# A change to a kernel

A Trainium2 kernel in raw Bass. Each change is traced through the code before it is run; then its result is given, and at the end why.

## The inputs

The reference program's inputs, by name, type and shape:

~~~text
x: float32 [625, 768]
src: int32 [10000]
dst: int32 [10000]
edge_type_4: int32 [10000]
L0_gnn_W1: float32 [4, 768, 768]
L0_gnn_root1: float32 [768, 768]
L0_gnn_b1: float32 [768]
L0_gnn_W2: float32 [4, 768, 768]
L0_gnn_root2: float32 [768, 768]
L0_gnn_b2: float32 [768]
L0_gnn_W3: float32 [4, 768, 768]
L0_gnn_root3: float32 [768, 768]
L0_gnn_b3: float32 [768]
L1_gnn_W1: float32 [768, 768]
L1_gnn_b1: float32 [768]
L1_gnn_W2: float32 [768, 768]
L1_gnn_b2: float32 [768]
L2_gnn_W1: float32 [768, 1024]
L2_gnn_a_src1: float32 [4, 256]
L2_gnn_a_dst1: float32 [4, 256]
L2_gnn_b1: float32 [1024]
L2_gnn_g1: float32 [1024]
L2_gnn_be1: float32 [1024]
L2_gnn_Wr1: float32 [768, 1024]
L2_gnn_br1: float32 [1024]
L2_gnn_W2: float32 [1024, 768]
L2_gnn_a_src2: float32 [1, 768]
L2_gnn_a_dst2: float32 [1, 768]
L2_gnn_b2: float32 [768]
L2_gnn_g2: float32 [768]
L2_gnn_be2: float32 [768]
L2_gnn_Wr2: float32 [1024, 768]
L2_gnn_br2: float32 [768]
L3_gnn_W1: float32 [768, 768]
L3_gnn_a_src1: float32 [8, 96]
L3_gnn_a_dst1: float32 [8, 96]
L3_gnn_b1: float32 [768]
L3_gnn_W2: float32 [768, 768]
L3_gnn_a_src2: float32 [1, 768]
L3_gnn_a_dst2: float32 [1, 768]
L3_gnn_b2: float32 [768]
~~~

## The kernel

This version passes the check below. Parts that the changes do not touch are left out, as marked.

~~~python
from contextlib import ExitStack
import concourse.bass as bass
from concourse import mybir
F32 = mybir.dt.float32
F32R = mybir.dt.float32r
BF16 = mybir.dt.bfloat16
FP16 = mybir.dt.float16
I32 = mybir.dt.int32
I16 = mybir.dt.int16
ALU = mybir.AluOpType
ACT = mybir.ActivationFunctionType
AX = mybir.AxisListType
# ... lines 13 to 16 left out
NB = N // BP
# ... lines 18 to 36 left out
HEADS3, C3 = 8, 96
# ... lines 38 to 56 left out
WPITCH = HW + 2 * HEADS3
# ... lines 58 to 63 left out
ACT_SPLITS = (BASE_L2 + WRING - 1) // WRING * WRING
AHEAD = WRING - 1
class Attention:
    def __init__(self, before, heads, c, k, pieces, residual, chunk, loops, events, kept):
        g = before
        self.index = g.index + 1 if g else 0
        self.heads, self.c, self.k, self.pieces, self.residual, self.chunk = heads, c, k, pieces, residual, chunk
        self.loops = loops
        self.w = c + 1
        self.by_head = not residual and heads > 1
        if self.by_head:
            self.tiles = [(h, b) for h in range(heads) for b in range(NB)]
        else:
            self.tiles = [(h, b) for b in range(NB) for h in range(heads)]
        if heads == 1:
            self.units = [(HW, HW + 1), (0, HW)] * NB
        elif residual:
            self.units = [(h * self.w, self.w) for h, b in self.tiles]
        else:
            self.units = [(h * self.w, self.w) for h in range(heads)]
        self.gemm0 = g.gemm0 + len(g.banks) if g else 0
        self.head0 = g.head0 + g.heads if g else 0
        self.tile0 = g.tile0 + len(g.tiles) if g else 0
        self.unit0 = g.unit0 + len(g.units) if g else 0
        n = len(pieces)
        if residual:
# ... lines 90 to 96 stand in the diff
        self.turn_banks = [5, 6, 7] if residual else [4, 5, 6, 7]
        self.parts = []
        for j in range(len(self.tiles)):
            for c in range(NB):
                if c == 0 or (j * NB + c) % 4 == 0:
                    self.parts.append([(j * NB + c) // 4, j, c, c + 1])
                else:
                    self.parts[-1][3] = c + 1
        self.turns = self.parts[-1][0] + 1
        self.part0 = g.part0 + len(g.parts) if g else 0
        self.turn0 = g.turn0 + g.turns if g else 0
        self.out_banks = 2 if self.by_head else 3 if residual else 4
        self.p_ring, self.g_ring = 4, 2
        self.source0 = (0 if g.index == 0 else g.source0 + len(g.tiles)) if g else 0
    def free_count(self, i):
        last = [j for j in range(i) if self.banks[j] == self.banks[i]]
        return self.gemm0 + last[-1] + 1 if last else 0
    def parts_of_tile(self, j):
        return self.part0 + max(i for i, p in enumerate(self.parts) if p[1] == j) + 1
    def parts_of_turn(self, v):
        return self.part0 + max(i for i, p in enumerate(self.parts) if p[0] == v) + 1
    def blocks_of_turn(self, v):
        return self.tile0 * NB + min(4 * (v + 1), len(self.tiles) * NB)
    def turns_within(self, tiles):
        return self.turns if tiles == len(self.tiles) else tiles * NB // 4
    def pair_bank(self, h):
        return 5 if self.residual else 4 if self.by_head else 2
    def out_bank(self, u):
# ... lines 125 to 131 stand in the diff
Q1 = Attention(Q0, 1, D, K8, PIECES, True, BASE_L2B, True, LONG_EVENTS, {})
Q2 = Attention(Q1, HEADS3, C3, KC, PIECES, False, BASE_L3, False, HEAD_EVENTS, {})
Q3 = Attention(Q2, 1, D, KC, PIECES, False, BASE_L3 + 2 * KC, False, PAIR_EVENTS, {})
LAYERS = (Q0, Q1, Q2, Q3)
A_ROWS = (("L2_gnn_a_src1", "L2_gnn_a_dst1"), ("L2_gnn_a_src2", "L2_gnn_a_dst2"),
          ("L3_gnn_a_src1", "L3_gnn_a_dst1"), ("L3_gnn_a_src2", "L3_gnn_a_dst2"))
PRE_RING = 4
def score_chunks():
    return [(i, p, k) for i, q in enumerate(LAYERS) for p in range(len(q.pieces)) for k in range(q.k)]
def score_slots():
    halves = [(1, 0, i) for i in range(H_UNITS)] + [(1, 1, i) for i in range(2 * NB, H_UNITS)]
    halves += [(2, 0, i) for i in range(1, H_UNITS)]
    chunks, table = list(range(len(PRE))), {}
    for at in halves:
        if chunks:
            n = 2 if PRE[chunks[0]][0] in (1, 3) else 1
            table[at], chunks = chunks[:n], chunks[n:]
    assert not chunks
    return table
PRE = score_chunks()
PRE_SLOTS = score_slots()
class Memory:
    def __init__(self, nc):
        base = (nc.sbuf_base + 63) // 64 * 64
        def at(name, shape, dt, offset):
            return nc.alloc_sbuf_tensor_at(name, shape, dt, offset=base + offset)
        self.ident = at("ident", [128, 128], F32, 0)
        self.ones = at("ones", [128, 16], F32, 512)
# ... lines 160 to 239 left out
        self.before = at("strictly_before", [128, BP], BF16, tail + 3072)
# ... lines 241 to 267 left out
        self.al_neg2 = at("al_src_slope_negative", [128, NB, HEADS3], F32, bias + 5056)
# ... lines 269 to 280 left out
        self.elu = at("elu_exp", [128, 2, NB, C3], F32, ah + 56416 + 8 * 4 * N)
# ... lines 282 to 291 left out
        self.al = at("al", [128, NB, 2 * HEADS3], F32, ah + 99008)
        (self.al_src2, self.al_max) = (at(n, [128, NB, HEADS3], F32, ah + 99008 + 320 + 160 * i) for i, n in enumerate(
            ("al_src_slope", "al_max")))
        self.row12 = at("row_steep_flat", [128, 2, NB, HEADS3], F32, bias + 8832)
        self.al_parts = at("al_parts", [128, NB * 2 * HEADS3], F32R, bias + 8832)
        self.row_sel = at("row_select", [128, HEADS3], F32R, bias + 9152)
        self.al_sum = at("al_sum", [128, NB, HEADS3], F32, ah + 99008 + 640)
        self.row1, self.row2 = self.row12[:, 0, :, :], self.row12[:, 1, :, :]
        self.al_steep = at("al_src_steep", [128, NB, HEADS3], F32, ah + 56416 + 23840)
        self.al_T = at("al_rows", [128, N], F32R, ah + 56416)
        def sums(name, i, offset):
            q = LAYERS[i]
            return at(name, [128, q.k, 2, q.heads], F32, offset)
# ... lines 305 to 315 left out
def program(nc, x, src, dst, etype, weights, rgcn_bias, gcn_bias, vec, out):
    ctx = ExitStack()
    with ctx:
        nc.disable_value_cache = True
        mem = Memory(nc)
# ... lines 321 to 466 left out
        gemm_read = sem("gemm_read")
# ... lines 468 to 532 left out
        def source_tile(q, h, k):
            i = h % 2 * NB + k
            return mem.more[0:BP, i, :] if q.by_head and i < 6 else mem.tiles[0:BP, i - 5 if q.by_head else 1 + k, :]
        def scored(q, h, k):
            return q.source0 + h * NB + k + 1
        def made_by_vector(q, h, k):
            return scored(q, h, k) - LATE * (h if q is Q2 else HEADS3 if q is Q3 else 0)
        def made_late(h, k):
            return LATE * h + k - (NB - LATE) + 1
        def apart(q, h):
            return q.by_head and h > 0
# ... lines 544 to 556 left out
        def half_bias(piece):
            return mem.par[1][0:BP, piece * HW:piece * HW + HW].rearrange("p (h c) -> p h c", c=C3)
# ... lines 559 to 568 left out
        LAST = HEADS3 - 1
        LATE = 3
# ... lines 571 to 574 left out
        def feat(q, m, h0=0, h1=None):
            v = mem.feat[0:BP, 0:NB * q.heads * q.w].rearrange("p (m h w) -> p m h w", m=NB, h=q.heads)
            return v[:, m, h0:q.heads if h1 is None else h1, 0:q.c]
        def feat_flat(q, m, a, e):
            v = mem.feat[0:BP, 0:NB * q.heads * q.w].rearrange("p (m n) -> p m n", m=NB)
            return v[:, m, a:e]
        def features_of(q, piece):
            a, width = piece
# ... lines 583 to 645 left out
        def _(pool):
# ... lines 647 to 660 left out
            nc.gpsimd.memset(mem.ones[:, :], 1.0)
# ... lines 662 to 755 left out
            def q0_residual(i):
                (a, width), m = Q0.pieces[i // NB], i % NB
                pool.wait_ge(gemm_read, Q0.gemm0 + NB * len(Q0.pieces) + i + 1)
# ... lines 759 to 762 left out
            split_to(Q0.chunk + 26)
            pool.wait_ge(params_loaded, 16 * 3)
            for i in range(NB * len(Q0.pieces)):
                if i == 10:
                    q0_gain(0)
                elif i == 13:
                    q0_gain(1)
                q0_residual(i)
                if i == 4:
                    split_to(Q0.chunk + 31)
                elif i == 8:
# ... lines 774 to 782 left out
            def q1_residual(m):
                r = mem.resid[0:BP, m, 0:D]
                pool.wait_ge(gemm_read, Q1.gemm0 + NB * (len(Q1.pieces) + 1) + m + 1)
# ... lines 786 to 790 left out
            split_to(Q1.chunk + 24)
# ... lines 792 to 811 left out
            for i, t in enumerate(late_counts):
                nc.gpsimd.tensor_copy(t, mem.ctot[0:BP, NB - LATE + i, 0:N]).then_inc(rows_added, 1)
            pool.wait_ge(rows_added, 1 + NB + LATE)
            def late_product(h, i):
                t = source_tile(Q2, h, NB - LATE + i)
                pool.wait_ge(tile_exp, scored(Q2, h, NB - LATE + i))
                nc.gpsimd.tensor_tensor(t, t, late_counts[i], ALU.mult).then_inc(late_ready, 1)
            def feature_bias(piece, m):
                pool.wait_ge(gemm_read, Q2.gemm0 + piece * NB + m + 1)
                f = feat(Q2, m, piece * (HEADS3 // 2), (piece + 1) * (HEADS3 // 2))
                nc.gpsimd.tensor_tensor(f, f, half_bias(piece), ALU.add).then_inc(feat_biased, 1)
            def unit_sum(h):
                e, t = mem.elu[0:BP, h % 2, :, :], strip(h)
# ... lines 825 to 832 left out
            for h in range(HEADS3):
                for i in range(LATE):
# ... lines 835 to 846 left out
        def _(act):
# ... lines 848 to 881 left out
            def h_hi(i, m, u, scale=None):
                act.wait_ge(h_done, i + 1)
                p, slot = span(m), i % 2
                if scale is None:
# ... lines 886 to 926 left out
            for step in plan:
# ... lines 928 to 931 left out
                elif step[0] == "tile" and step[1] == 0 and step[2] in ACT_SOURCES:
                    sources(ACT_SOURCES[step[2]])
                elif step[0] == "copy":
                    copy_sources(*step[1:])
                elif step[0] == "root":
# ... lines 937 to 939 left out
                    if last_sweep is not None:
# ... lines 941 to 943 left out
                elif step[0] == "sweep":
# ... lines 945 to 957 left out
            for i in range(H_LAYER):
# ... lines 959 to 965 left out
                elif i < 4 + (NREL - 1) * NB:
# ... lines 967 to 974 left out
            def load_chunk(c):
# ... lines 976 to 989 left out
                act.dma_start(mem.pre_raw[:, c % PRE_RING, :],
                              weights[q.chunk + p * q.k + k:q.chunk + p * q.k + k + 1, :, :].rearrange("a p n -> p (a n)")
# ... lines 992 to 1046 left out
            def load_row(name, row, width):
                act.dma_start(row[0:BP, 0:width],
# ... lines 1049 to 1051 left out
            def split_hi(end):
                for c in range(chunks_split[0], min(end, NCHUNKS)):
                    act.wait_ge(raw_loaded[c % RAW], 16 * (c // RAW + 1))
                    act.wait_ge(w_used, c - WRING + 1)
                    nc.scalar.activation(mem.wh[:, c % WRING, :], mem.raw[:, c % RAW, :], ACT.Copy
                                         ).then_inc(w_hi_ready, 1)
                chunks_split[0] = max(chunks_split[0], min(end, NCHUNKS))
# ... lines 1059 to 1062 left out
            def keep_flat(q, h):
                if apart(q, h):
                    act.wait_ge(flat_sent, h)
                else:
                    act.wait_ge(pair_sent, q.head0 + h - HEADS2 + 1)
                nc.scalar.activation(blocks(flat_row(h)), pair_row(q, h, 1)[:, :, 0:BP], ACT.Copy).then_inc(flat_kept, 1)
            def source_exp(q, h, k):
                t = source_tile(q, h, k)
                act.wait_ge(tile_scored, scored(q, h, k))
                nc.scalar.activation(t, t, ACT.Exp, bias=mem.al_src2[0:BP, k, h:h + 1]).then_inc(tile_exp, 1)
            def source_below(h, k):
                t = source_tile(Q2, h, k)
                act.wait_ge(tile_scored, scored(Q2, h, k))
                nc.scalar.activation(t, t, ACT.Relu, bias=mem.al_neg2[0:BP, k, h:h + 1], scale=-1.0).then_inc(below_zero, 1)
            def source_exp_below(h, k):
                t = source_tile(Q2, h, k)
                act.wait_ge(below_zero, made_late(h, k))
                nc.scalar.activation(t, t, ACT.Exp, scale=-1.0).then_inc(tile_exp, 1)
            exps_made = {q.index: 0 for q in LAYERS}
            def exps(q, tiles):
                for v in range(exps_made[q.index], q.turns_within(tiles)):
                    act.wait_ge(g_turned, q.blocks_of_turn(v))
                    last = min(4 * v + 4, len(q.tiles) * NB)
                    for n in range(4 * v, last):
                        h, b = q.tiles[n // NB]
                        t = turned_part(q, v, n, n + 1)
# ... lines 1089 to 1100 stand in the diff
                    if g < NB:
                        ins = nc.scalar.activation(mem.al[0:BP, m, 0:2 * q.heads], bank(bank_, HW, HW + 2 * q.heads), ACT.Copy)
                        if g == NB - 1:
                            ins.then_inc(al_ready, 1)
                        elif q is Q2:
                            ins.then_inc(al_read, 1)
                    a, width = q.pieces[piece % n]
                    b = bank(bank_, 0, width)
                    if q is Q2 and g < NB - 1:
                        continue
                    if q is Q2 and g == NB - 1:
                        act.wait_ge(gemm_read, Q2.gemm0 + NB - 1)
                    if a % q.c == 0 and width % q.c == 0:
                        ins = nc.scalar.activation(feat(q, m, a // q.c, (a + width) // q.c),
                                                   b.rearrange("p (h c) -> p h c", c=q.c), ACT.Copy)
                    else:
                        for h, p, e, off in features_of(q, (a, width)):
                            ins = nc.scalar.activation(feat_flat(q, m, h * q.w + p, h * q.w + e),
                                                       b[:, off:off + e - p], ACT.Copy)
                    ins.then_inc(gemm_read, 1)
                    if g == NB - 1:
                        act.wait_ge(al_turned, q.index + 1)
                        w, a = 2 * q.heads, row_col(q)
                        nc.scalar.activation(mem.al_T[0:w, 0:4 * BP], ps[0:w, a:a + 4 * BP], ACT.Copy)
                        nc.scalar.activation(mem.al_T[0:w, 4 * BP:N], ps[0:w, a + 512:a + 512 + BP], ACT.Copy).then_inc(al_copied, 1)
                        if q.index:
# ... lines 1127 to 1133 stand in the diff
                    elif piece == 1 and q is Q1 and m == NB - 1:
                        for k in range(NB):
                            source_exp(q, 0, k)
                    if g in loads:
                        load_row(*loads[g])
                    if m == NB - 1:
                        for step, h in q.kept_after.get(piece, ()):
                            split_hi(q.chunk + q.k + step + 7)
                            keep_row(h)
            def last_hi(g):
                piece, m = g // NB, g % NB
                act.wait_ge(gemm_done, Q3.gemm0 + g + 1)
                nc.scalar.activation(mem.last_hi[0:BP, m, piece * HW:piece * HW + HW], bank(Q3.banks[g], 0, HW), ACT.Copy
                                     ).then_inc(feat_hi_ready, 1)
            def prob_hi(k):
                act.wait_ge(tile_ready, made_by_vector(Q3, 0, k))
                nc.scalar.activation(mem.prob_hi[k][0:BP, :], source_tile(Q3, 0, k), ACT.Copy).then_inc(prob_hi_ready, 1)
            def last_features():
                for m in range(NB):
                    if m == NB - 1:
                        split_hi(Q3.chunk + WRING)
                    act.wait_ge(gemm_done, Q3.gemm0 + m + 1)
                    ins = nc.scalar.activation(mem.al[0:BP, m, 0:2], bank(Q3.banks[m], HW, HW + 2), ACT.Copy)
                    if m == NB - 1:
                        ins.then_inc(al_ready, 1)
                    last_hi(m)
# ... lines 1160 to 1163 left out
                split_hi(NCHUNKS)
                keep_flat(Q3, 0)
                source_exp(Q3, 0, 0)
                source_exp(Q3, 0, 1)
                for k in range(NB):
                    prob_hi(k)
                    last_hi(NB + k)
                    if k + 2 < NB:
                        source_exp(Q3, 0, k + 2)
            def residual_read(q, i):
                n = len(q.pieces)
                p, m = i // NB, i % NB
                if m == NB - 1:
                    split_hi(min(q.chunk + (n + p + 1) * q.k + min(q.k + 1, 8), q.end + (5 if q.index else 4)))
                a, width = q.pieces[p]
                g = NB * n + i
                act.wait_ge(gemm_done, q.gemm0 + g + 1)
                nc.scalar.activation(mem.resid[0:BP, m, a:a + width], bank(q.banks[g], 0, width), ACT.Copy
                                     ).then_inc(gemm_read, 1)
# ... lines 1183 to 1202 left out
            split_hi(Q0.chunk + KC + 4)
            act.wait_ge(counts_kept, 1)
            def load_part(name, row, a, width, done):
                act.dma_start(row[0:BP, 0:width],
# ... lines 1207 to 1210 left out
            split_hi(Q0.chunk + 26)
# ... lines 1212 to 1226 left out
            for j in range(4 * NB + 7):
# ... lines 1228 to 1240 left out
                if j == 17:
                    split_hi(Q0.end + AHEAD)
            act.wait_ge(layer_ready, NB)
            load_part("L2_gnn_b2", par[1], 0, D, b2_loaded)
            split_hi(Q0.end + AHEAD)
# ... lines 1246 to 1252 left out
            split_hi(Q1.chunk + 25)
            for i in range(NB + 1):
                residual_read(Q1, i)
            for s in range(NB + 2):
                if s + 1 < NB:
                    residual_read(Q1, NB + s + 1)
                if s == NB - 1:
                    split_hi(Q1.end + 7)
# ... lines 1261 to 1265 left out
                elif s == NB:
                    split_hi(Q1.end + AHEAD)
# ... lines 1268 to 1277 left out
            split_hi(Q1.end + AHEAD)
            feature_product(Q2)
            def elu_exp(h):
                if h < LAST:
                    act.wait_ge(part_read, Q2.unit0 + h + 1)
                else:
                    act.wait_ge(last_scaled, 1)
                if h >= 2:
                    act.wait_ge(layer_ready, NB + h - 1)
                nc.scalar.activation(mem.elu[0:BP, h % 2, :, :], strip(h), ACT.Exp).then_inc(elu_out, 1)
                if h < LAST:
                    nc.scalar.activation(strip(h), strip(h), ACT.Relu).then_inc(elu_pos, 1)
            def turn_hi_x3(n):
                m, i = X3_UNITS[n]
                u = unit(KC, m, i)
                act.wait_ge(turned, T_Q[3] + n + 1)
                nc.scalar.activation(unit_out(mem.xh, u), unit_in(X3_BANKS[n], u), ACT.Copy).then_inc(xT_hi_ready, 1)
            def head_read(h):
                act.wait_ge(z_ready, len(Q0.units) + NB + h + 1)
                for m in range(NB):
                    ins = nc.scalar.activation(strip(h)[:, m, :], head_out(h)[:, m, 0:C3], ACT.Copy,
                                               scale=mem.z[0:BP, m, h % 2:h % 2 + 1])
                ins.then_inc(part_read, 1)
            def head_exps(h):
                for k in range(NB - LATE):
                    source_exp(Q2, h, k)
                for k in range(NB - LATE, NB):
                    source_below(h, k)
# ... lines 1306 to 1312 stand in the diff
                        turn_hi_x3(n)
                if h + 1 < HEADS3:
                    keep_flat(Q2, h + 1)
                if h:
                    head_read(h - 1)
                if h + 1 < HEADS3:
                    head_exps(h + 1)
                else:
                    elu_exp(h - 1)
                split_hi(min(chunks_split[0] + 3, Q2.end + AHEAD))
            elu_exp(LAST)
            for n in range(NB, 2 * NB):
                turn_hi_x3(n)
            last_features()
            for s in range(NB - 1):
                std(5)(s)
                norm(5, x_nat, x_res)(s)
            std(5)(NB - 1)
            norm(5, lambda m: x_nat(m)[:, 0:HW], lambda m: x_res(m)[:, 0:HW])(NB - 1)
            act.wait_ge(normed[5], NB)
            act.dma_start(out.rearrange("(m p) d -> p m d", p=BP)[:, NB - 1, 0:HW], mem.xres[0:BP, NB - 1, 0:HW]
                          ).then_inc(stored, 16)
        @block.vector
        def _(dve):
            steps = [0]
            def link(ins):
# ... lines 1339 to 1459 left out
            for step in plan:
                if step[0] == "fill":
                    fill(step[1])
                elif step[0] == "sorted":
# ... lines 1464 to 1466 left out
                elif step[0] == "weights":
                    weights_lo(*step[1:])
                elif step[0] == "lower":
                    turn_lo(0, KC, mem.xh, mem.xl, False, step[1])
                elif step[0] == "tile":
# ... lines 1472 to 1476 left out
                elif step[0] == "odd":
                    decode(*step[1:])
            def h_lo(i, m, u, scale=None):
# ... lines 1480 to 1482 left out
                if scale is None:
# ... lines 1484 to 1585 left out
            def relation_sum(l, f, r, m):
# ... lines 1587 to 1592 left out
                elif l == 0:
                    dve.wait_ge(early_read, 2 * NB)
                    plus = o
                elif l < RLAYERS - 1:
# ... lines 1597 to 1625 left out
            def weight_sum(raw, row, out):
# ... lines 1627 to 1630 left out
                return nc.vector.tensor_tensor_reduce(
                    out=mem.pre_out[:, n % 2, 0:raw.shape[-1]], in0=raw, in1=row, scale=1.0, scalar=0.0,
                    op0=ALU.mult, op1=ALU.add, accum_out=out).then_inc(pre_sums, 1)
            def score_weights(c):
# ... lines 1635 to 1641 left out
                if i == 2:
                    h0, heads = a // q.c, width // q.c
# ... lines 1644 to 1650 left out
                    for side in range(2):
                        m = pre_n[0] - 2 + side
                        dve.wait_ge(pre_sums, m + 1)
                        nc.vector.tensor_reduce(mem.sums2_early[:, k, side, h0:h0 + heads],
                                                mem.pre_out[:, m % 2, :].rearrange("p (h c) -> p h c", h=heads),
# ... lines 1656 to 1669 left out
            def scores_split(i):
                q = LAYERS[i]
                w, first = 2 * q.heads, q.chunk % WRING
# ... lines 1673 to 1682 left out
            def beside(l, f, i):
# ... lines 1684 to 1724 left out
                if l == RLAYERS - 1:
                    if f == 0 and i == 0:
                        dve.wait_ge(xres_ready, NB)
                    if f == 1:
                        if i < NB:
                            stat(i, 0, x_nat(i, 0, HW))
                        elif i < 2 * NB:
                            gcn_lo(i - NB)
                        elif i == 2 * NB + 1:
                            over_rows(2 * NREL + 1, mem.ch, 0, 512)
                        elif i == 2 * NB + 2:
# ... lines 1736 to 1778 left out
            def masks(n):
# ... lines 1780 to 1784 left out
                row = bank(7, 0, e - a)
                nc.vector.tensor_scalar(mem.mask_loop[0:BP, m, a:e], row, 0.0, NEG, ALU.is_equal, ALU.mult)
                ins = nc.vector.tensor_scalar(mem.mask_plain[0:BP, m, a:e], row, 0.0, NEG, ALU.is_equal, ALU.mult)
                if a <= m * BP < e:
                    link(ins)
                    link(nc.vector.tensor_tensor(mem.diag[0:BP, :], row[:, m * BP - a:m * BP - a + BP],
# ... lines 1791 to 1843 left out
            def last_lo(g):
                piece, m = g // NB, g % NB
                dve.wait_ge(feat_hi_ready, g + 1)
                part = slice(piece * HW, piece * HW + HW)
                nc.vector.tensor_tensor(mem.last_lo[0:BP, m, part], bank(Q3.banks[g], 0, HW),
                                        mem.last_hi[0:BP, m, part].bitcast(F32), ALU.subtract).then_inc(gemm_read, 1)
# ... lines 1850 to 1853 left out
            def scores_begin(q):
                if q is Q3:
                    one = mem.ones[0:BP, 0:2 * NB].rearrange("p (m c) -> p m c", m=NB)
# ... lines 1857 to 1859 left out
                else:
                    v = mem.feat[0:BP, 0:NB * q.heads * q.w].rearrange("p (h w) -> p h w", w=q.w)
                    link(nc.vector.memset(v[:, :, q.c:q.w], 1.0))
                w = 2 * q.heads
                nc.vector.tensor_tensor(mem.row_sel[0:w, 0:q.heads], mem.ident[0:w, 0:q.heads], mem.ident[0:w, q.heads:w],
                                        ALU.add)
                if q is Q2:
                    dve.wait_ge(heads_bias_loaded, 16)
                    for m in range(NB - 1):
                        dve.wait_ge(gemm_done, Q2.gemm0 + m + 1)
                        dve.wait_ge(al_read, m + 1)
                        f = bank(Q2.banks[m], 0, HW).rearrange("p (h c) -> p h c", c=C3)
                        nc.vector.tensor_tensor(feat(Q2, m, 0, HEADS3 // 2), f, half_bias(0), ALU.add).then_inc(gemm_read, 1)
                if q is Q3:
# ... lines 1874 to 1878 left out
                link(nc.vector.tensor_copy(hi_, mem.al[0:BP, :, 0:q.heads]))
                nc.vector.tensor_tensor(lo_, mem.al[0:BP, :, 0:q.heads], hi_.bitcast(F32), ALU.subtract).then_inc(al_split, 1)
                if q is Q3:
                    last_lo(NB - 1)
                link(nc.vector.tensor_scalar(mem.al_src2[0:BP, :, 0:q.heads], mem.al[0:BP, :, 0:q.heads], SLOPE, None,
                                             ALU.mult))
                if q is Q2:
                    link(nc.vector.tensor_scalar(mem.al_neg2[0:BP, :, :], mem.al[0:BP, :, 0:q.heads], -SLOPE, None, ALU.mult))
                if q.index:
                    link(nc.vector.tensor_scalar(mem.al_steep[0:BP, :, 0:q.heads], mem.al[0:BP, :, 0:q.heads], 1.0 - SLOPE, None,
# ... lines 1889 to 1891 left out
            def largest(q, h, m):
# ... lines 1893 to 1895 left out
                elif m == 0:
# ... lines 1897 to 1905 left out
            def columns(q, h, end):
                if h == end:
                    return
                dve.wait_ge(max_done, (q.head0 + end) * NB)
                u, m_, d = mem.al_sum[0:BP, :, h:end], mem.al_max[0:BP, :, h:end], mem.al[0:BP, :, q.heads + h:q.heads + end]
                link(nc.vector.tensor_tensor(u, m_, d, ALU.add))
                link(nc.vector.scalar_tensor_tensor(m_, u, SLOPE, u, ALU.mult, ALU.max))
                nc.vector.tensor_tensor(mem.row1[0:BP, :, h:end], d, m_, ALU.subtract)
                ins = nc.vector.scalar_tensor_tensor(mem.row2[0:BP, :, h:end], d, SLOPE, m_, ALU.mult, ALU.subtract)
                ins.then_inc(cols_ready, end - h)
            parts_made = {q.index: 0 for q in LAYERS}
            def probs(q, tiles):
                cnt = mem.cnt_loop if q.loops else mem.ctot
                end = [i for i, part in enumerate(q.parts) if part[0] < q.turns_within(tiles)][-1] + 1
                for v, j, c0, c1 in q.parts[parts_made[q.index]:end]:
# ... lines 1921 to 1923 left out
                    if i >= 0 and c0 == 0:
                        if not q.by_head:
                            dve.wait_ge(part_done, q.unit0 + i + 1)
                        elif i % NB == NB - 1:
# ... lines 1928 to 1934 left out
            def score(q, h, k):
                if k == 0:
                    dve.wait_ge(pair_sent, q.head0 + h - HEADS2 + 1)
                    dve.wait_ge(flat_kept, q.head0 + h - HEADS2 + 1)
                    if q.by_head and h >= 2:
                        dve.wait_ge(part_done, q.unit0 + h - 1)
                nc.vector.scalar_tensor_tensor(blocks(source_tile(q, h, k)), pair_row(q, h, 0)[:, :, 0:BP],
                                               mem.al_steep[0:BP, k, h:h + 1], blocks(flat_row(h)), ALU.add, ALU.max
                                               ).then_inc(tile_scored, 1)
            def finish(q, h, k):
                cnt, t = mem.cnt_loop if q.loops else mem.ctot, source_tile(q, h, k)
                dve.wait_ge(tile_exp, scored(q, h, k))
                nc.vector.scalar_tensor_tensor(t, t, 1.0, cnt[0:BP, k, 0:N], ALU.min, ALU.mult).then_inc(tile_ready, 1)
            def maxima(q, h):
                for m in range(NB):
                    largest(q, h, m)
            def scores_of(q, h):
                maxima(q, h)
                columns(q, h, h + 1)
# ... lines 1954 to 1981 left out
            def q0_feature_bias(p):
                dve.wait_ge(gemm_read, Q0.gemm0 + NB * (p + 1))
                f = mem.feat[0:BP, 0:NB * Q0.heads * Q0.w].rearrange("p (m n) -> p m n", m=NB)
# ... lines 1985 to 1988 left out
            def q1_feature_bias(m):
                dve.wait_ge(gemm_read, Q1.gemm0 + NB * len(Q1.pieces))
# ... lines 1991 to 1994 left out
            for h in range(HEADS2):
                scores_of(Q0, h)
# ... lines 1997 to 2037 left out
            scores_of(Q1, 0)
            for step in (score, finish):
# ... lines 2040 to 2052 left out
                    q1_out(s - 1)
                    shift(4)(s - 1)
                if s < NB:
                    link(q1_stat(s, 1))
                    var(3, s)
                    shift(3)(s)
            def head_z(h):
                dve.wait_ge(part_done, Q2.unit0 + h + 1)
                if h >= 2:
                    dve.wait_ge(part_read, Q2.unit0 + h - 1)
                inverse(mem.z[0:BP, :, h % 2], head_out(h)[:, :, C3], True).then_inc(z_ready, 1)
            def last_head():
                e, t, z = mem.elu[0:BP, LAST % 2, :, :], strip(LAST), mem.z[0:BP, :, LAST % 2:LAST % 2 + 1]
                dve.wait_ge(part_done, Q2.unit0 + HEADS3)
                link(inverse(mem.z[0:BP, :, LAST % 2], head_out(LAST)[:, :, C3], True))
                nc.vector.tensor_tensor(t, head_out(LAST)[:, :, 0:C3], z.to_broadcast([BP, NB, C3]), ALU.mult
                                        ).then_inc(last_scaled, 1)
                dve.wait_ge(last_scaled, 1)
                dve.wait_ge(elu_out, HEADS3)
                link(nc.vector.tensor_scalar(e, e, 1.0, -1.0, ALU.min, ALU.add))
                nc.vector.scalar_tensor_tensor(t, t, 0.0, e, ALU.max, ALU.add).then_inc(last_ready, 1)
            def turn_lo_x3(n):
                m, i = X3_UNITS[n]
                u = unit(KC, m, i)
                dve.wait_ge(xT_hi_ready, T_Q[3] + n + 1)
                nc.vector.tensor_tensor(unit_out(mem.xl, u), unit_in(X3_BANKS[n], u), unit_out(mem.xh, u).bitcast(F32),
# ... lines 2079 to 2093 stand in the diff
                if h:
                    head_z(h - 1)
                if h + 3 < HEADS3:
                    maxima(Q2, h + 3)
                if h + 1 < HEADS3:
                    head_scores(h + 1)
            for n in range(NB):
                turn_lo_x3(n)
            last_head()
            for n in range(NB, 2 * NB):
                turn_lo_x3(n)
            dve.sem_inc(part_read, 1)
            def last_half(b, half):
                dve.wait_ge(part_done, Q3.unit0 + 2 * b + half + 1)
                a = 0 if half else HW
                t = mem.xn[0:BP, b, a:a + HW]
                dve.wait_ge(res_biased, b + 1)
                link(nc.vector.scalar_tensor_tensor(t, bank(Q3.out_bank(2 * b + half), 0, HW), mem.z[0:BP, b, 0:1],
                                                    x_res(b, a, a + HW), ALU.mult, ALU.add))
                dve.sem_inc(part_read, 1)
                return stat(b, 1 - half, t)
            scores_begin(Q3)
            scores_of(Q3, 0)
            score(Q3, 0, 0)
            score(Q3, 0, 1)
            finish(Q3, 0, 0)
            for k in range(NB):
                if k + 2 < NB:
                    score(Q3, 0, k + 2)
                if k + 1 < NB:
                    finish(Q3, 0, k + 1)
# ... lines 2125 to 2137 left out
        def _(pe):
# ... lines 2139 to 2165 left out
            def aggregate(counts, s, slot, i, after_gemm, free=None, width=HW):
                pe.wait_ge(h_lo_ready, i + 1)
                p = span(s)
                for m in range(NB):
                    if s == 0 and free is not None:
# ... lines 2171 to 2267 left out
            def tile_sums(s, t):
                if t == 0 and s:
                    begin_sweep(s)
                elif t == 0:
# ... lines 2272 to 2287 left out
            for step in plan:
                if step[0] == "perms":
                    permute(step[1])
                elif step[0] == "turn":
# ... lines 2292 to 2294 left out
                elif step[0] == "root":
                    early(*step[1:], step[1:] in ((0, 1), (1, 1)))
                elif step[0] == "tile":
# ... lines 2298 to 2329 left out
            def wait_bank(l, u):
# ... lines 2331 to 2333 left out
                elif l == 0:
                    return
                elif v < 0 and l == 1:
                    pe.wait_ge(h_lo_ready, H_LAYER + v + 1)
                elif v < 0:
                    pe.wait_ge(root_read, (l - 1) * 2 * NB + v + 1)
                elif v % HALF < H_UNITS:
# ... lines 2341 to 2367 left out
            def relations(l, f, first=0):
                for i in range(first, H_UNITS):
# ... lines 2370 to 2376 left out
                    elif l == 0 and f == 1:
# ... lines 2378 to 2406 left out
            def gcn_product(layer, f, s):
# ... lines 2408 to 2411 left out
                elif layer == 0 and n == 2:
                    pe.wait_ge(xT_lo_ready, T_L1 - UNITS + 7)
                elif layer == 0:
# ... lines 2415 to 2417 left out
                elif f == 0:
# ... lines 2419 to 2484 left out
            def first_piece(q, xh, xl, u0, m):
                pe.wait_ge(xT_lo_ready, u0 + (NB + m + 1 if q.index == 3 else 2 * (m + 1)))
                if q.index in (1, 2):
# ... lines 2488 to 2491 left out
                    else:
                        pe.wait_ge(gemm_read, before.gemm0 + len(before.banks))
                if m == 0:
                    pe.wait_ge(wa_ready, q.index + 1)
                width = HW + 2 * q.heads
                gemm_block(bank(q.banks[m], 0, width), xh, xl, m, q.k, q.chunk, q.chunk, width, True).then_inc(gemm_done, 1)
                owed[0] = m == NB - 1
            def chunk_block(q, xh, xl, piece, j, m):
                n = len(q.pieces)
                c = q.chunk + piece * q.k + j
                slot, width = c % WRING, q.pieces[piece % n][1]
# ... lines 2503 to 2505 left out
                g = piece * NB + m
                if j == 0 and q.free_count(g):
                    pe.wait_ge(gemm_read, q.free_count(g))
# ... lines 2509 to 2518 left out
                elif m == NB - 1:
                    ins.then_inc(w_used, 1)
            def residual_unit(q, xh, xl, i):
                n = len(q.pieces)
                p, m = i // NB, i % NB
                g, c, width = NB * n + i, q.chunk + (n + p) * q.k, q.pieces[p][1]
                pe.wait_ge(gemm_read, q.free_count(g))
                gemm_block(bank(q.banks[g], 0, width), xh, xl, m, q.k, c, c, width, True, owed=owed[0]).then_inc(gemm_done, 1)
                owed[0] = m == NB - 1
            def turn_scores(q):
                pe.wait_ge(al_split, q.index + 1)
                if not q.residual:
                    pe.wait_ge(gemm_read, q.gemm0 + NB)
                w = 2 * q.heads
                for m in range(NB):
                    a = row_col(q) + (m * BP if m < NB - 1 else 512)
                    ins = nc.tensor.transpose(ps[0:w, a:a + BP], mem.al_parts[0:BP, m * w:(m + 1) * w].bitcast(F32),
                                              mem.ident[0:BP, 0:BP])
                ins.then_inc(al_turned, 1)
            def send_row(q, h):
                if h == 0:
                    pe.wait_ge(al_copied, q.index + 1)
                else:
                    pe.wait_ge(max_done, (q.head0 + h) * NB)
                w = 2 * q.heads
                for p, e, a, z in score_pieces(row_col(q)):
                    one, row = mem.row_sel[0:w, h:h + 1], mem.al_T[0:w, a:z]
                    if (z - a) % 2:
                        one, row = one.bitcast(F32), row.bitcast(F32)
                    ins = nc.tensor.matmul(ps[0:BP, p:e], one.to_broadcast([w, BP]), row, start=True, stop=True)
                ins.then_inc(row_sent, 1)
            def send_columns(q, h):
                pe.wait_ge(cols_ready, q.head0 + h + 1)
# ... lines 2552 to 2558 stand in the diff
                        ins = nc.tensor.matmul(pair_row(q, h, i)[:, m, 0:BP], row.to_broadcast([BP, BP]),
                                               mem.ident[0:BP, 0:BP], start=True, stop=True)
                    if i and apart(q, h):
                        ins.then_inc(flat_sent, 1)
                ins.then_inc(pair_sent, 1)
            def turn_tile(q, j):
                pe.wait_ge(g_ready, j + 1)
                ring = len(q.turn_banks)
                for c in range(NB):
                    n = j * NB + c
                    v = n // 4
                    if n % 4 == 0:
                        if v >= ring:
                            pe.wait_ge(prob_ready, q.parts_of_turn(v - ring))
                        else:
                            pe.wait_ge(max_done, q.heads * NB)
                    nc.tensor.transpose(turned_part(q, v, n, n + 1), g_tile(q, j)[:, nodes(c)], mem.ident[0:BP, 0:BP]
                                        ).then_inc(g_turned, 1)
            def sum_unit(q, j, u):
                h, b = q.tiles[j]
                a, width = q.units[u]
                if u >= q.out_banks:
                    pe.wait_ge(part_read, q.unit0 + u - q.out_banks + 1)
                for k in range(NB):
                    if q.index and u == 0:
                        pe.wait_ge(tile_ready, made_by_vector(q, 0, k))
# ... lines 2585 to 2591 left out
            def sum_tile(q, j, between=None):
# ... lines 2593 to 2596 left out
                if j == 0:
                    pe.wait_ge(gemm_read, q.gemm0 + NB * len(q.pieces))
                    if q.loops:
                        pe.wait_ge(feat_biased, NB * (q.index + 1))
                if q.heads == 1:
                    sum_unit(q, j, 2 * j).then_inc(part_done, 1)
                    if between is not None:
# ... lines 2604 to 2607 left out
            def sum_head(h, first, end):
                if h == 0 and first == 0:
                    pe.wait_ge(gemm_read, Q2.gemm0 + NB * len(Q2.pieces))
                if h in (0, HEADS3 // 2):
# ... lines 2612 to 2614 left out
                for k in range(first, end):
                    if k >= NB - LATE:
# ... lines 2617 to 2625 left out
                            owed[0] = False
                if end == NB:
                    ins.then_inc(part_done, 1)
            def turn_x3(n):
                m, i = X3_UNITS[n]
                if i:
                    pe.wait_ge(layer_ready, NB + LAST)
                    pe.wait_ge(last_ready, 1)
                else:
                    pe.wait_ge(layer_ready, NB + 4)
                    pe.wait_ge(max_done, (Q2.head0 + HEADS3) * NB)
                    if n >= 2:
                        pe.wait_ge(tile_scored, scored(Q2, LAST, NB - 1))
                used = [p for p in range(n) if X3_BANKS[p] == X3_BANKS[n]]
                if used:
                    pe.wait_ge(xT_lo_ready, T_Q[3] + used[-1] + 1)
                b = X3_BANKS[n] * 512
                for j, (c, _) in enumerate(unit(KC, m, i)):
                    ins = nc.tensor.transpose(ps[:, b + j * BP:b + (j + 1) * BP], of(mem.resid)(m, c), mem.ident[0:BP, 0:BP])
                ins.then_inc(turned, 1)
            def chunks_and_scores(q, xh, xl):
                def events(p):
                    for what, h in q.events.get(p, ()):
                        if what == "scores":
                            turn_scores(q)
                        elif what == "row":
                            send_row(q, h)
                        else:
                            send_columns(q, h)
                p, whole = 0, q.k - 2
                for piece in range(1, len(q.pieces)):
                    for j in range(whole):
                        for m in range(NB):
                            events(p)
                            chunk_block(q, xh, xl, piece, j, m)
                            p += 1
                    for m in range(NB):
                        for j in range(whole, q.k):
                            events(p)
                            chunk_block(q, xh, xl, piece, j, m)
                            p += 1
            def turn_unit(column, u0, n, k, banks):
                used = [p for p in range(n) if turn_bank(p, banks) == turn_bank(n, banks)]
                if used:
                    pe.wait_ge(xT_lo_ready, u0 + used[-1] + 1)
                b = turn_bank(n, banks) * 512
                for j, (c, _) in enumerate(unit(k, n // 2, n % 2)):
                    ins = nc.tensor.transpose(ps[:, b + j * BP:b + (j + 1) * BP], column(n // 2, c), mem.ident[0:BP, 0:BP])
                ins.then_inc(turned, 1)
            def q0_begin(m):
                first_piece(Q0, mem.xh, mem.xl, T_Q[0], m)
            turn_q0 = turn_normed(1, T_Q[0])
            for m in range(NB):
                if m == NB - 1:
                    pe.wait_ge(mask_read, 2 * NB)
                    turn_q0(0)
                gcn_sum(1, 1, m)
            for m in range(NB):
                if m < NB - 1:
# ... lines 2685 to 2687 left out
            def turn_x8(n):
                pe.wait_ge(layer_ready, n // 2 + 1)
                if n < 2:
                    pe.wait_ge(gemm_read, Q0.gemm0 + NB * len(Q0.pieces) + (15 if n else 10))
# ... lines 2692 to 2736 left out
            for h in range(HEADS3):
# ... lines 2738 to 2740 left out
                if h + 3 < HEADS3:
# ... lines 2742 to 2745 left out
            def q3_half(i, m):
                width = HW + 2 * Q3.heads
# ... lines 2748 to 2754 left out
                for j in range(i * (KC // 2), (i + 1) * (KC // 2)):
                    if m == 0:
                        pe.wait_ge(w_lo_ready, Q3.chunk + j + 1)
                    slot = (Q3.chunk + j) % WRING
# ... lines 2759 to 2785 left out
            def last_first_block(k):
                pe.wait_ge(prob_lo_ready, k + 1)
                pe.wait_ge(gemm_read, Q3.gemm0 + NB + max(k + 1, 2))
# ... lines 2789 to 2810 left out
def weight_stream(i):
    import numpy as np
    chunks = []
    for layer in "123":
# ... lines 2815 to 2818 left out
        for piece in PIECES:
            for m in rel if layer == "1" else rel + [root]:
                chunks += lay_chunks([(m, [piece])])
# ... lines 2822 to 2854 left out
~~~

## The check

Each version is built for the chip and then run in the instruction-level simulator with its race detector on. The run must end, and the outputs must be finite and agree with the reference within bounds. A version can fail by a data race, a semaphore race, a deadlock, NaN or inf, wrong values, a read of memory that it has not written, or a refusal by the build. The simulator fills memory that was never written with NaN and refuses most reads of bytes that still belong to an earlier tile.

## Change 1, to the kernel above

~~~diff
--- before.py
+++ after.py
@@ -90,7 +90,7 @@
             first = list(range(NB)) if g is None else [2, 0, 1, 3, 4]
             self.banks = first * n + [4 if i % 2 and (i < 10 or heads == 1) else 3 for i in range(NB * n)]
         else:
-            self.banks = ([1, 2, 0, 3, 4] if heads > 1 else [0, 2, 3, 4, 1]) + [b % 8 for b in range(NB, NB * n)]
+            self.banks = [1, 2, 0, 3, 4, 7, 0, 1, 7, 0] if heads > 1 else [0, 2, 3, 4, 1, 5, 6, 7, 0, 1]
         self.end = chunk + (2 if residual else 1) * n * k
         self.events, self.kept_after = events, kept
         self.row_bank = 5 if residual else 2
@@ -125,7 +125,7 @@
         return (5, 6, 2, 3)[u % 4] if self.index == 3 else u % self.out_banks
 PAIR_EVENTS = {3: (("scores", 0),), 6: (("row", 0),), 16: (("send", 0),)}
 LONG_EVENTS = {3: (("scores", 0),), 6: (("row", 0),), 24: (("send", 0),)}
-HEAD_EVENTS = {2: (("scores", 0),), 5: (("row", 0),), 14: (("row", 1),), 23: (("row", 2),), 26: (("send", 0),)}
+HEAD_EVENTS = {2: (("scores", 0),), 4: (("row", 0),), 12: (("row", 1),), 20: (("row", 2),), 22: (("send", 0),)}
 Q0 = Attention(None, HEADS2, C2, KC, PIECES1, True, BASE_L2, True,
                {4: (("scores", 0),), 10: (("row", 0),), 20: (("row", 1),), 35: (("row", 2),), 50: (("row", 3),)},
                {0: ((1, 0), (4, 1)), 1: ((7, 2), (10, 3))})
@@ -1089,12 +1089,22 @@
                         ins = nc.scalar.activation(t, t, ACT.Exp, bias=mem.al_src2[0:BP, n % NB, h:h + 1])
                     ins.then_inc(exp_done, 1)
                 exps_made[q.index] = max(exps_made[q.index], q.turns_within(tiles))
+            def first_exps(k):
+                if k < NB - LATE:
+                    source_exp(Q2, 0, k)
+                else:
+                    source_below(0, k)
+                    source_exp_below(0, k)
             def feature_product(q, loads={}):
                 n = len(q.pieces)
                 for g, bank_ in enumerate(q.banks[0:NB * n]):
                     piece, m = g // NB, g % NB
                     if m == 0 and piece:
                         split_hi(q.chunk + (piece + 1) * q.k + 8)
+                        if q is Q2:
+                            nc.scalar.activation(mem.elu[0:1, 0, 0, 0:1], mem.ones[0:1, 0:1], ACT.Exp)
+                    if piece and q is Q2 and m >= 2:
+                        first_exps(m - 2)
                     elif g == NB - 1:
                         split_hi(q.chunk + WRING)
                     act.wait_ge(gemm_done, q.gemm0 + g + 1)
@@ -1127,7 +1137,7 @@
                             split_hi(q.chunk + q.k + 10)
                         else:
                             split_hi(q.chunk + q.k + 8)
-                    elif piece == 1 and q is Q2 and m == 2:
+                    elif piece == 1 and q is Q2 and m == 0:
                         keep_flat(q, 0)
                     elif piece == 1 and q is Q1 and m == 0:
                         keep_flat(q, 0)
@@ -1306,7 +1316,8 @@
                     source_exp_below(h, k)
                     if k == NB - LATE and h >= 2:
                         elu_exp(h - 2)
-            head_exps(0)
+            for k in range(3, NB):
+                first_exps(k)
             for h in range(HEADS3):
                 if h == LAST:
                     for n in range(NB):
@@ -2079,15 +2090,18 @@
                                         ALU.subtract).then_inc(xT_lo_ready, 1)
             scores_begin(Q2)
             def head_scores(h):
-                for k in range(NB):
-                    if k == NB - LATE + 1:
-                        if h % 2:
-                            columns(Q2, h + 1, min(h + 3, HEADS3))
-                        for i in range(NB - LATE):
-                            finish(Q2, h, i)
+                at = NB - LATE + 1 if h else NB
+                for k in range(at):
                     score(Q2, h, k)
-            scores_of(Q2, 0)
-            scores_of(Q2, 1)
+                if h % 2:
+                    columns(Q2, h + 1, min(h + 3, HEADS3))
+                for k in range(NB - LATE):
+                    finish(Q2, h, k)
+                for k in range(at, NB):
+                    score(Q2, h, k)
+            maxima(Q2, 0)
+            maxima(Q2, 1)
+            columns(Q2, 0, 2)
             maxima(Q2, 2)
             head_scores(0)
             for h in range(HEADS3):
@@ -2552,7 +2566,7 @@
                 if h:
                     pe.wait_ge(tile_scored, scored(q, h - 1, NB - 1))
                 if q.by_head and h < 2:
-                    pe.wait_ge(gemm_read, q.gemm0 + NB + 2 + h)
+                    pe.wait_ge(gemm_read, q.gemm0 + NB + 4 * h)
                 for i in (1, 0):
                     for m in range(NB):
                         row = mem.row12[0:BP, i, m, h:h + 1]
~~~

### Trace

1. The hunks, in the diff's order:
 - Q2's PSUM `banks` become `[1, 2, 0, 3, 4, 7, 0, 1, 7, 0]`. Q3's list becomes a literal.
 - `HEAD_EVENTS` moves row 0 to 4, row 1 to 12, row 2 to 20 and send 0 to 22.
 - New `first_exps` on the Scalar engine, called from `feature_product` for piece 1, m >= 2. It touches source tiles, `tile_scored`, `tile_exp` and `below_zero`. A one-element Exp into `mem.elu` is also added.
 - `keep_flat(q, 0)` moves from m == 2 to m == 0.
 - `head_exps(0)` becomes `first_exps(3)` and `first_exps(4)`.
 - Vector: `head_scores` is reordered, and `maxima` for heads 0 and 1 precedes one `columns(Q2, 0, 2)`.
 - `send_columns` waits on `gemm_read` for `NB + 4*h` instead of `NB + 2 + h`.

2. Sizes. The first half of the old list has five banks and `list(range(NB))` pairs with `[2, 0, 1, 3, 4]`, so NB = 5. The old tail `range(NB, NB * n)` is replaced by five literals, so n = 2. The passing events include position 26 for Q2's one further piece, which has NB * k positions, so k is at least 6. `HEADS3 // 2 * C3` = 384 = HW columns, 1536 bytes, so each block fills most of one 2 KiB bank. Q3's literal `[0, 2, 3, 4, 1, 5, 6, 7, 0, 1]` equals the old expression, so nothing changes there.

3. Q2's groups. g = 0..4 use banks 1, 2, 0, 3, 4. g = 5..9 now use 7, 0, 1, 7, 0, where they used 5, 6, 7, 0, 1. Within piece 1, g = 5 and g = 8 share bank 7, and g = 6 and g = 9 share bank 0. Is one of each pair finished before the other begins? `chunks_and_scores` sets `p, whole = 0, q.k - 2` and runs `for j in range(whole): for m in range(NB): ... chunk_block(...)`. Only afterwards does it run `for m in range(NB): for j in range(whole, q.k)`. With k = 6, positions 0 to 19 are j = 0..3 over all five m, and positions 20 to 29 finish the m one at a time.

4. First trips, in PE order:
 - p = 0: j = 0, m = 0, g = 5, bank 7. `free_count(5)` finds no earlier 7 in the list and returns 0, so there is no wait from it.
 - p = 1: g = 6, bank 0. `last` is [2], so it waits `gemm_read >= gemm0 + 3`. The Vector engine posts that in `scores_begin(Q2)` after `gemm_done` for m = 2, so it closes.
 - p = 2: scores event, then g = 7, bank 1. `last` is [0], wait `gemm0 + 1`. It closes. The scores event itself waits `al_split` and `gemm0 + 5`, which come from reads of g = 0..4.
 - p = 3: g = 8, bank 7. `last` is [5], so `free_count(8)` = gemm0 + 6, and the code runs `if j == 0 and q.free_count(g): pe.wait_ge(gemm_read, q.free_count(g))`.

5. Who can post increment gemm0 + 6? g = 0..3 are posted by the Vector engine (`if q is Q2 and g < NB - 1: continue` keeps the Scalar engine from posting them). g = 4 is the Scalar engine's `ins.then_inc(gemm_read, 1)`. That makes gemm0 + 5. The sixth is the Scalar engine's read of g = 5, which first runs `act.wait_ge(gemm_done, q.gemm0 + g + 1)` with g = 5, that is gemm0 + 6.

6. Who can post `gemm_done` gemm0 + 6? The first five come from `first_piece`. The sixth belongs to the completed group g = 5, whose last chunk j = 5 is at p = 21 on the same PE queue. Posting sites in lines 2509 to 2518 are left out, but a group not yet fed j = 1..5 cannot be complete at p = 0. The queue is stopped at p = 3, before p = 21. PE waits for `gemm_read`, the Scalar engine waits for `gemm_done`, and `gemm_done` waits for PE. The Trainium skill's TensorE page says matmuls start and complete in program order and that only weight loads are pulled ahead, so p = 21 cannot pass the wait.

7. Could another increment lift `gemm_read` to gemm0 + 6? Later increments printed are `residual_read` for Q0 and Q1, already counted inside gemm0, and `last_lo` for Q3, which comes after all of Q2. A stray one would break the passing code's exact counts. The middle case fails in the same way: g = 9 at p = 4 has bank 0 with `last` [2, 6], so it waits gemm0 + 7, needing g = 6 finished at p = 23. Lines 2503 to 2505 and the call site are left out, but the printed function has no branch that makes Q2 run m by m.

8. The remaining places, briefly. In `feature_product` the inserted `if piece and ...` makes `elif g == NB - 1` belong to it; at g = 4 piece is 0, so `split_hi` still runs. For piece 1, m = 2 calls `first_exps(0)`, m = 3 `first_exps(1)`, m = 4 `first_exps(2)`, and 3 and 4 follow later, so each k is exponentiated once and in order. `made_late` for k = 2 is 1, then 2 and 3, as the code counted before.

9. `send_columns` for h = 0 waits gemm0 + 5, which frees bank 4; Q2 no longer puts groups in 5 and 6. For h = 1 it waits gemm0 + 9, covering g = 8, the last user of bank 7. Those counts fit the new list.

10. `columns(Q2, 0, 2)` waits `max_done` for two heads and raises `cols_ready` by 2. Head 1's maxima need row 1, issued at p = 12, and send 0 comes at p = 22, so no cycle arises there alone. The rewritten `head_scores(0)` scores all five k before `finish`, which suits the Scalar engine's order. The small Exp reads `ones` (memset to 1.0) and writes one element of `elu`; earlier users of those bytes lie in left-out lines, so that stays open.

11. Forecast: the certain fault is the reuse of banks 7 and 0 inside a piece whose five groups are open together. PE stops at position 3 of Q2's second piece, on every schedule, before any changed score or exponent of Q2's head 0 can matter. The expected result is a hang.

Verdict before the run: it deadlocks (chance of passing: 4 in 100).

### Result

The version deadlocked.

~~~text
DeadlockException: Deadlock detected!
simulate(): machine quiescent with 45 timeline(s) still parked — deadlock:
  core 0 I-1052: parked on SemWait { wait: SyncWait { sync_type: semaphore, id: 151, ant_name: Some("w_hi_ready"), wait_mode: sem_ge_imm, wait_value: Some(289), wait_reg: None }, receive_overhead_ns: 35 }
  core 0 I-16962: parked on SemWait { wait: SyncWait { sync_type: semaphore, id: 201, ant_name: Some("gemm_read"), wait_mode: sem_ge_imm, wait_value: Some(56), wait_reg: None }, receive_overhead_ns: 29 }
[cut]
~~~

## Trying a fix

Steps 4 to 6 hold: with Q2.gemm0 likely 50, `gemm_read` 56 is g = 8's wait. Both groups and output stop there; the rest is cut. `w_hi_ready` 289 is likely the split past `q.chunk + 16`. The repair needs m-by-m blocks and that split later.

~~~diff
--- before.py
+++ after.py
@@ -1100,8 +1100,8 @@
                 for g, bank_ in enumerate(q.banks[0:NB * n]):
                     piece, m = g // NB, g % NB
-                    if m == 0 and piece:
+                    if m == (NB - 1 if q is Q2 else 0) and piece:
                         split_hi(q.chunk + (piece + 1) * q.k + 8)
-                        if q is Q2:
-                            nc.scalar.activation(mem.elu[0:1, 0, 0, 0:1], mem.ones[0:1, 0:1], ACT.Exp)
+                    if q is Q2 and g == NB:
+                        nc.scalar.activation(mem.elu[0:1, 0, 0, 0:1], mem.ones[0:1, 0:1], ACT.Exp)
                     if piece and q is Q2 and m >= 2:
                         first_exps(m - 2)
@@ -2667,5 +2667,5 @@
                         else:
                             send_columns(q, h)
-                p, whole = 0, q.k - 2
+                p, whole = 0, 0 if q is Q2 else q.k - 2
                 for piece in range(1, len(q.pieces)):
                     for j in range(whole):
~~~

Groups 5 and 6 end at p = 5 and 11, before groups 8 and 9 start at p = 18 and 24. `keep_flat` gets its send at p = 22. The late `split_hi` needs m = 4 blocks, which need only reads already made. Events keep their positions, all below 30. The risks are the left-out lines on `owed`, the weight ring and the Pool's order, and the early Exp into `elu`. Chance of passing: 77 in 100.

The patched version passed the check.

The pass confirms that with Q2's piece 1 run m by m the two shared banks no longer block the PE queue. The patched version was not run on a chip. The patch cures the fault and keeps the bank list and earlier events; it gives up the chunk-by-chunk order for Q2. Moving `split_hi` to m = 4 was not tested alone, and its need rests on a guess at the left-out WRING and `w_used` lines.

## Why change 1 failed

The deciding rule is in the code: a wait on the PE queue for the read of a group cannot close while that group's last chunk stands later on the same queue. The Trainium skill's TensorE page adds that matmuls keep program order. Before the change, the five groups of piece 1 had the distinct banks 5, 6, 7, 0, 1, so none waited for another of its own piece. A chip would hang too (not run).

The trace in hindsight. The trace's forecast of a hang was right. Steps 4 to 6 decided it, and they hold.

Step 6 names the Scalar engine's `gemm_done` wait only. `split_hi` comes before it and may park first on `w_used`; WRING is left out, and either way g = 5 is never read. Steps 3 and 6 took k = 6 where step 2 showed only at least 6; a larger k moves the last chunk later.

The value of the `gemm_read` wait fits step 7's reading of the left-out call site but does not settle it alone, since the Pool engine's `feature_bias` wait for piece 1 and m = 0 has that value too. Step 7's other case, g = 9, is never reached in the failing version. The small Exp into `elu`, left open in step 10, stands in the patched version, and the check passed with it.

To carry over. When a bank list is altered, check each reuse against the loop order: if groups are opened chunk by chunk across all tiles, two groups of the same piece cannot share a bank behind a wait for the first one's read.
